# Moving half of the last layer's weight contraction to the tensor engine and rearranging the start-up work across engines

A Trainium2 kernel in raw Bass, reviewed for correctness before it was run.

## The reference

~~~python
import numpy as np
import jax
import jax.numpy as jnp
def _softmax(x, axis=-1):
    return jax.nn.softmax(x, axis=axis)
def _gelu(x):
    return jax.nn.gelu(x, approximate=True)
def _silu(x):
    return jax.nn.silu(x)
def _sigmoid(x):
    return jax.nn.sigmoid(x)
def _layernorm(x, axis=-1, eps=1e-05):
    m = jnp.mean(x, axis=axis, keepdims=True)
    v = jnp.var(x, axis=axis, keepdims=True)
    return (x - m) / jnp.sqrt(v + eps)
def _scatter_add(tgt, idx, src, axis=0):
    return tgt.at[idx].add(src)
def _segment_sum(src, seg, n):
    return jax.ops.segment_sum(src, seg, n)
kernel_name = 'mk_rec_standalone_d1_rec_r8_704400'
def setup_inputs(seed: int=0):
    np.random.seed(seed)
    _w = jnp.asarray
    def _rec_inputs():
        import jax
        import jax.numpy as jnp
        _rk = jax.random.key(seed)
        r_inputs = -0.00103678 + 1.00048 * jax.random.normal(jax.random.fold_in(_rk, 1), (512, 40, 16), jnp.float32)
        return r_inputs
    r_inputs = _rec_inputs()
    def _L0_rec_setup():
        import jax, jax.numpy as jnp
        import numpy as np
        B, M, D = (256, 40, 16)
        UNITS = [100, 100, 100]
        W_SCALE = 0.05
        key = jax.random.key(seed)
        ks = jax.random.split(key, 6)
        inputs = jax.random.normal(ks[0], (B, M, D), dtype=jnp.float32)
        W0 = jax.random.normal(ks[1], (M, M, UNITS[0]), dtype=jnp.float32) * W_SCALE
        W1 = jax.random.normal(ks[2], (M, UNITS[0], UNITS[1]), dtype=jnp.float32) * W_SCALE
        W2 = jax.random.normal(ks[3], (M, UNITS[1], UNITS[2]), dtype=jnp.float32) * W_SCALE
        b0 = jnp.zeros((UNITS[0],), dtype=jnp.float32)
        b1 = jnp.zeros((UNITS[1],), dtype=jnp.float32)
        b2 = jnp.zeros((UNITS[2],), dtype=jnp.float32)
        lin_w = jax.random.normal(ks[4], (sum(UNITS), 1), dtype=jnp.float32) * W_SCALE
        lin_b = jnp.zeros((1,), dtype=jnp.float32)
        return {'inputs': inputs, 'W0': W0, 'W1': W1, 'W2': W2, 'b0': b0, 'b1': b1, 'b2': b2, 'lin_w': lin_w, 'lin_b': lin_b}
    _L0_rec_all = _L0_rec_setup()
    _L0_rec_in = {k: v for k, v in _L0_rec_all.items() if k in ('W0', 'W1', 'W2', 'b0', 'b1', 'b2', 'lin_w', 'lin_b')}
    del _L0_rec_all
    return {'r_inputs': r_inputs, 'L0_rec_W0': _L0_rec_in['W0'], 'L0_rec_W1': _L0_rec_in['W1'], 'L0_rec_W2': _L0_rec_in['W2'], 'L0_rec_b0': _L0_rec_in['b0'], 'L0_rec_b1': _L0_rec_in['b1'], 'L0_rec_b2': _L0_rec_in['b2'], 'L0_rec_lin_w': _L0_rec_in['lin_w'], 'L0_rec_lin_b': _L0_rec_in['lin_b']}
def reference(r_inputs, L0_rec_W0, L0_rec_W1, L0_rec_W2, L0_rec_b0, L0_rec_b1, L0_rec_b2, L0_rec_lin_w, L0_rec_lin_b):
    import jax
    import jax.numpy as jnp
    def _L0_rec_ref(inputs, W0, W1, W2, b0, b1, b2, lin_w, lin_b):
        import jax, jax.numpy as jnp
        import numpy as np
        B, M, D = (256, 40, 16)
        UNITS = [100, 100, 100]
        W_SCALE = 0.05
        Ws = [W0, W1, W2]
        bs = [b0, b1, b2]
        base = inputs
        curr = base
        logit = []
        for Wk, bk in zip(Ws, bs):
            z = jnp.einsum('bid,bjd->bdij', base, curr)
            curr = jnp.einsum('bdij,ijh->bhd', z, Wk) + bk[None, :, None]
            logit.append(curr)
        pooled = jnp.sum(jnp.concatenate(logit, axis=1), axis=-1)
        out = pooled @ lin_w + lin_b
        return out
    y = _L0_rec_ref(r_inputs, L0_rec_W0, L0_rec_W1, L0_rec_W2, L0_rec_b0, L0_rec_b1, L0_rec_b2, L0_rec_lin_w, L0_rec_lin_b)
    return y
_drawn_inputs = setup_inputs
def setup_inputs(seed=0):
    import zlib
    import numpy as np
    out = dict(_drawn_inputs(seed))
    spreads = {'L0_rec_b0': (0.0, 0.1), 'L0_rec_b1': (0.0, 0.292), 'L0_rec_b2': (0.0, 0.294)}
    factors = {}
    for name, (base, spread) in spreads.items():
        noise = np.random.default_rng([zlib.crc32(name.encode()), seed]).standard_normal(out[name].shape)
        drawn = base * np.exp(spread * noise) if base else spread * noise
        out[name] = jnp.asarray(drawn.astype(out[name].dtype))
    for name, factor in factors.items():
        out[name] = (out[name] * factor).astype(out[name].dtype)
    return out
~~~

## The kernel before

This version passed the check below.

~~~python
from contextlib import ExitStack
import concourse.bass as bass
from concourse import mybir
B, M, D = 512, 40, 16
H = 100
F = M + 1
J = H + 1
T = 3
C = (F // 2 + 1) // T
K = T * F
U = D // 2
N = 2 * B
NCH = U * C
SLOTS = 2 * C
LATE = C + 2
GATHER_AT = 2
LAG = 7
BODY = 2 * C
GI = 5
NG = M // GI + 1
DR = 64
DW = F + 2 + 3 * (C - 1)
SEL = range(1, C)
W1_CUTS = (0, 2, 4, 6, NG)
SMALL = DR + H + 3 + 128 + T * (C - 1)
LOW_AT = 64
XS = LOW_AT + F + 1
WARM, WARM_2 = 30, 4
WQ_AT = (8,9)
WQ_CUTS = (0, 2, C)
GATHER = [(side, t, piece) for piece in range(2) for t in range(T) for side in range(2)]
POOL_GATHERS = [GATHER[i] for i in (4, 5, 11)]
SP_GATHERS = [g for g in GATHER if g not in POOL_GATHERS]
VP = 4
VK = M // VP
WC_CUTS = (0, 1, 3, C)
def build(nc, xa, xw, w0_pairs, w1x, w2h, small, out):
    fp32, f32r = mybir.dt.float32, mybir.dt.float32r
    ALU, ACT = mybir.AluOpType, mybir.ActivationFunctionType
    with ExitStack() as ctx:
        def sb(name, shape, dt=fp32):
            return ctx.enter_context(nc.sbuf_tensor(name, shape, dt))
        def sem(name):
            return ctx.enter_context(nc.semaphore(name))
        z_high = sb("z_high", [128, SLOTS, N], f32r)
        z_low = sb("z_low", [128, SLOTS, N], f32r)
        xb_z = sb("xb_z", [128, C, N])
        x_a = sb("x_a", [128, 2, N])
        wc_high = sb("wc_high", [128, C * J], f32r)
        wc_low = sb("wc_low", [128, C * J], f32r)
        wq_high = sb("wq_high", [128, C * J], f32r)
        wq_low = sb("wq_low", [128, C * J], f32r)
        pair_sb = sb("pair_sb", [128, 2, C * J])
        w2_d = sb("w2_d", [112, F * J])
        w1_post = sb("w1_post", [112, F * J])
        v_kh = sb("v_kh", [H, M])
        small_sb = sb("small_sb", [112, SMALL])
        select_r = sb("select_r", [XS, 128 + T * (C - 1)], f32r)
        const_sb = sb("const_sb", [1, 1])
        ones = sb("ones", [J, 1])
        warm_sb = sb("warm_sb", [128, B], mybir.dt.bfloat16)
        acc = sb("acc", [J, N])
        out_sb = sb("out_sb", [1, B])
        v_sb = small_sb[0:J, 0:DR]
        lw3_rows = small_sb[0:H, DR:DR + H]
        lw3, b2 = (small_sb[0:H, DR + H + i:DR + H + i + 1] for i in range(2))
        linb = small_sb[0:1, DR + H + 2:DR + H + 3]
        select_sb = small_sb[0:XS, DR + H + 3:]
        x_split = z_high[:, SLOTS - 1, :]
        c1_sb = [w1_post[0:J, i * N:(i + 1) * N] for i in range(2)]
        prod = w1_post[0:J, 2 * N:3 * N]
        c1_ps = [ctx.enter_context(nc.psum_tensor(f"c1_ps{i}", [128, N], fp32)) for i in range(2)]
        q_ps = [ctx.enter_context(nc.psum_tensor(f"q_ps{i}", [128, N], fp32)) for i in range(2)]
        sel_ps = dict(zip(SEL, (c1_ps[1], c1_ps[0], c1_ps[1], c1_ps[1], q_ps[0], q_ps[1])))
        const_ps = q_ps[0][0:1, 0:1]
        warm_ps = q_ps[1][:, 0:B]
        d_ps = [t[:, h * B:(h + 1) * B] for t in (q_ps[1], q_ps[0]) for h in range(2)]
        out_ps = c1_ps[0][0:1, 0:B]
        d_dram = nc.dram_tensor("d_dram", [DR, DW * J], fp32, kind="Internal")
        xb_loaded = [sem(f"xb_loaded{c}") for c in range(C)]
        xa_loaded = [sem(f"xa_loaded{i}") for i in range(2)]
        w0_loaded = sem("w0_loaded")
        w1_loaded = [sem(f"w1_loaded{i}") for i in range(len(W1_CUTS) - 1)]
        w2_loaded = [sem(f"w2_loaded{i}") for i in range(VP)]
        small_loaded, selected = sem("small_loaded"), sem("selected")
        d_stored = sem("d_stored")
        dpair_loaded = [sem(f"dpair_loaded{i}") for i in range(len(WQ_CUTS) - 1)]
        dpair_loaded_pool = [sem(f"dpair_loaded_pool{i}") for i in range(len(WQ_CUTS) - 1)]
        out_stored = sem("out_stored")
        w2_scaled, w2_scaled_pool = sem("w2_scaled"), sem("w2_scaled_pool")
        v_summed, v_copied = sem("v_summed"), sem("v_copied")
        const_done = sem("const_done")
        const_copied = sem("const_copied")
        dgroup_done, dgroup_copied = sem("dgroup_done"), sem("dgroup_copied")
        wc_sums, wc_highs, wc_ready = sem("wc_sums"), sem("wc_highs"), sem("wc_ready")
        wq_sums, wq_highs, wq_ready = sem("wq_sums"), sem("wq_highs"), sem("wq_ready")
        filled, equals_cleared = sem("filled"), sem("equals_cleared")
        z_done, high_done, low_done = sem("z_done"), sem("high_done"), sem("low_done")
        c1_done, c1_psum_free, c1_copied = sem("c1_done"), sem("c1_psum_free"), sem("c1_copied")
        z_slots_free, q_psum_free = sem("z_slots_free"), sem("q_psum_free")
        xa_high, xa_split = sem("xa_high"), sem("xa_split")
        acc_done = sem("acc_done")
        last_q_done = sem("last_q_done")
        last_done, total_done, out_ready = sem("last_done"), sem("total_done"), sem("out_ready")
        block = ctx.enter_context(nc.Block())
        def w2_piece(i):
            return w2_d[0:H, i * VK * H:(i + 1) * VK * H].rearrange("h (k g) -> h k g", g=H)
        lw3_piece = lw3_rows.unsqueeze(1).to_broadcast([H, VK, H])
        def gather_d(eng, pieces, loaded):
            for side, t, piece in pieces:
                c0 = max(WQ_CUTS[piece], 1 if side == 1 and t == 0 else 0)
                c1 = WQ_CUTS[piece + 1]
                a, b = 2 - t, 2 + T * c0
                row, column, c_step = (a, b, T) if side == 0 else (b, a, T * DW)
                src = bass.AP(tensor=d_dram, offset=(row * DW + column) * J,
                              ap=[[(DW + 1) * J, F], [c_step * J, c1 - c0], [1, J]])
                eng.dma_start(pair_sb[F * t:F * (t + 1), side, c0 * J:c1 * J].rearrange("p (c j) -> p c j", j=J), src
                              ).then_inc(loaded[piece], 16)
        @block.sync
        def _(sp):
            def load_xa(u, par):
                sp.dma_start(x_a[:, par, :], xa[:, bass.ds(u * N, N)]).then_inc(xa_loaded[par], 16)
            def load_xb(u, c):
                sp.dma_start(xb_z[:, c, :], xw[T * c:T * c + 128, bass.ds(u * N, N)]).then_inc(xb_loaded[c], 16)
            def load_w0():
                sp.dma_start(pair_sb[:, :, :], w0_pairs).then_inc(w0_loaded, 16)
            def load_w2(i):
                cols = slice(i * VK * H, (i + 1) * VK * H)
                sp.dma_start(w2_d[:, cols], w2h[:, cols]).then_inc(w2_loaded[i], 16)
            def load_w1(i):
                cols = slice(W1_CUTS[i] * GI * J, min(W1_CUTS[i + 1] * GI, F) * J)
                sp.dma_start(w1_post[:, cols], w1x[:, cols]).then_inc(w1_loaded[i], 16)
            sp.dma_start(small_sb[:, :], small).then_inc(small_loaded, 16)
            for i in range(VP):
                load_w2(i)
            load_xa(0, 0)
            load_xb(0, 0)
            for i in range(len(W1_CUTS) - 1):
                load_w1(i)
            load_w0()
            def store_d(column, i, n, rows=DR):
                sp.dma_start(d_dram[0:rows, column * J:(column + n) * J], w2_d[0:rows, i * J:(i + n) * J]
                             ).then_inc(d_stored, 16)
            load_xa(1, 1)
            sp.wait_ge(dgroup_copied, 4)
            store_d(2, 0, 4 * GI)
            store_d(F + 2, 0, T * (C - 1), 48)
            sp.wait_ge(low_done, 1)
            load_xb(1, 0)
            sp.wait_ge(dgroup_copied, NG)
            store_d(2 + 4 * GI, 4 * GI, F - 4 * GI)
            store_d(0, F - 2, 2)
            for c in range(1, C):
                if c == GATHER_AT:
                    sp.wait_ge(equals_cleared, 1)
                    sp.wait_ge(d_stored, 16 * 4)
                    gather_d(sp, SP_GATHERS, dpair_loaded)
                sp.wait_ge(low_done, c + 1)
                load_xb(1, c)
            with sp.Fori(0, U // 2 - 1) as it:
                for par in range(2):
                    u = it * 2 + (2 + par)
                    sp.wait_ge(z_done, (it * 2 + (1 + par)) * C)
                    load_xa(u, par)
                    for c in range(C):
                        sp.wait_ge(low_done, (it * 2 + (1 + par)) * C + (c + 1))
                        load_xb(u, c)
            sp.wait_ge(out_ready, 1)
            sp.dma_start(out, out_sb[:, :]).then_inc(out_stored, 16)
            sp.wait_ge(out_stored, 16)
        @block.vector
        def _(dve):
            def scale_w2(i):
                dve.wait_ge(w2_loaded[i], 16)
                nc.vector.tensor_tensor(w2_piece(i), w2_piece(i), lw3_piece, ALU.mult).then_inc(w2_scaled, 1)
            def sum_v(i, scaled, n):
                dve.wait_ge(scaled, n)
                nc.vector.tensor_reduce(out=v_kh[:, i * VK:(i + 1) * VK], in_=w2_piece(i), op=ALU.add,
                                        axis=mybir.AxisListType.X).then_inc(v_summed, 1)
            def form(it, m):
                u, c = divmod(m, C)
                dve.wait_ge(xa_loaded[u % 2], it * 16 + 16 * (u // 2 + 1))
                if m in SEL:
                    dve.wait_ge(selected, SEL.index(m) + 1)
                    x_b = sel_ps[m][0:K, :]
                else:
                    dve.wait_ge(xb_loaded[c], it * 32 + 16 * (u + (0 if c in SEL else 1)))
                    x_b = xb_z[0:K, c, :]
                nc.vector.tensor_tensor(xb_z[0:K, c, :], x_a[0:K, u % 2, :], x_b, ALU.mult).then_inc(z_done, 1)
            def split(it, m):
                c = m % C
                dve.wait_ge(high_done, it * BODY + (m + 1))
                dve.wait_ge(z_slots_free, it * BODY + (m + 1))
                nc.vector.tensor_tensor(z_low[0:K, m % SLOTS, :], xb_z[0:K, c, :],
                                        z_high[0:K, m % SLOTS, :].bitcast(fp32), ALU.subtract).then_inc(low_done, 1)
            def product(it, u):
                dve.wait_ge(z_slots_free, it * BODY + (SLOTS + C * (u + 1)))
                dve.wait_ge(c1_copied, it * 2 + (u + 1))
                dve.wait_ge(acc_done, it * 2 + (u + 1))
                nc.vector.tensor_tensor(prod, q_ps[u % 2][0:J, :], c1_sb[u % 2], ALU.mult).then_inc(q_psum_free, 1)
                dve.wait_ge(q_psum_free, it * 2 + (u + 3))
                nc.vector.tensor_tensor(acc[:, :], acc[:, :], prod, ALU.add).then_inc(acc_done, 1)
            def last_product(cols):
                nc.vector.tensor_tensor(prod[:, cols], q_ps[1][0:J, cols], c1_sb[1][:, cols],
                                        ALU.mult).then_inc(last_done, 1)
            def steps(it, m0):
                for m in range(m0, m0 + BODY):
                    if m != LATE:
                        form(it, m)
                    if m >= 20 and (m - 20) % C == 0:
                        product(it, (m - 20) // C)
                    if m > 0:
                        split(it, m - 1)
                    if m == LATE:
                        form(it, m)
            dve.wait_ge(small_loaded, 16)
            scale_w2(0)
            sum_v(0, w2_scaled, 1)
            scale_w2(1)
            sum_v(1, w2_scaled, 2)
            scale_w2(3)
            sum_v(2, w2_scaled_pool, 1)
            sum_v(3, w2_scaled, 3)
            steps(0, 0)
            with dve.Fori(0, NCH // BODY - 1) as it:
                steps(it, BODY)
            split(0, NCH - 1)
            product(0, U - 2)
            dve.wait_ge(acc_done, U)
            nc.vector.tensor_tensor(acc[:, 0:B], acc[:, 0:B], acc[:, B:N], ALU.add).then_inc(acc_done, 1)
            dve.wait_ge(c1_copied, U)
            dve.wait_ge(acc_done, U)
            dve.wait_ge(last_q_done, 1)
            last_product(slice(0, B))
            dve.wait_ge(last_done, 1)
            dve.wait_ge(acc_done, U + 1)
            nc.vector.tensor_tensor(acc[:, 0:B], acc[:, 0:B], prod[:, 0:B], ALU.add).then_inc(acc_done, 1)
            dve.wait_ge(last_q_done, 2)
            last_product(slice(B, B + B // 2))
            last_product(slice(B + B // 2, N))
        @block.scalar
        def _(act):
            def round_high(it, m):
                act.wait_ge(z_done, it * BODY + (m + 1))
                act.wait_ge(z_slots_free, it * BODY + (m + 1))
                nc.scalar.activation(z_high[0:K, m % SLOTS, :], xb_z[0:K, m % C, :], ACT.Copy).then_inc(high_done, 1)
            def copy_c1(it, u):
                act.wait_ge(c1_done, it * 2 + (u + 1))
                if u >= 1:
                    act.wait_ge(q_psum_free, it * 2 + (u + 1))
                nc.scalar.activation(c1_sb[u % 2], c1_ps[u % 2][0:J, :], ACT.Copy).then_inc(c1_copied, 1)
                act.wait_ge(c1_copied, it * 2 + (u + 1))
                act.sem_inc(c1_psum_free, 1)
            def copy_v():
                act.wait_ge(v_summed, VP)
                nc.scalar.activation(v_sb[0:H, 0:1], v_kh[:, M - 1:M], ACT.Copy)
                nc.scalar.activation(v_sb[0:H, 2:2 + M], v_kh[:, :], ACT.Copy)
                nc.scalar.activation(v_sb[0:H, F + 2:DR], v_kh[:, 0:DR - F - 2], ACT.Copy).then_inc(v_copied, 1)
            def copy_d(g):
                n = (GI if g < NG - 1 else 1) * J
                act.wait_ge(dgroup_done, g + 1)
                nc.scalar.activation(w2_d[0:DR, g * GI * J:g * GI * J + n], d_ps[g % 4][0:DR, 0:n],
                                     ACT.Copy).then_inc(dgroup_copied, 1)
            def weights_high(i, cuts, sums, high, highs):
                cols = slice(cuts[i] * J, cuts[i + 1] * J)
                act.wait_ge(sums, i + 1)
                nc.scalar.activation(high[0:K, cols], pair_sb[0:K, 0, cols], ACT.Copy).then_inc(highs, 1)
            act.wait_ge(const_done, 1)
            nc.scalar.activation(const_sb[:, :], const_ps, ACT.Identity, bias=linb,
                                 scale=float(D)).then_inc(const_copied, 1)
            nc.scalar.activation(select_r[:, :], select_sb, ACT.Copy)
            act.wait_ge(xa_loaded[0], 16)
            nc.scalar.activation(x_split[0:XS], x_a[0:XS, 0, :], ACT.Copy).then_inc(xa_high, 1)
            copy_v()
            round_high(0, 0)
            copy_d(0)
            round_high(0, 1)
            for g in range(1, 4):
                copy_d(g)
            round_high(0, 2)
            copy_d(4)
            weights_high(0, WC_CUTS, wc_sums, wc_high, wc_highs)
            copy_d(5)
            round_high(0, 3)
            copy_d(6)
            copy_d(7)
            copy_d(8)
            weights_high(1, WC_CUTS, wc_sums, wc_high, wc_highs)
            round_high(0, 4)
            weights_high(2, WC_CUTS, wc_sums, wc_high, wc_highs)
            act.wait_ge(dgroup_copied, NG)
            for m in range(5, BODY):
                if m == C:
                    act.wait_ge(z_done, C)
                    act.sem_inc(q_psum_free, 2)
                    act.sem_inc(c1_psum_free, 2)
                if m == 20 - LAG:
                    copy_c1(0, 0)
                for i in range(len(WQ_CUTS) - 1):
                    if WQ_AT[i] == m:
                        weights_high(i, WQ_CUTS, wq_sums, wq_high, wq_highs)
                round_high(0, m)
            with act.Fori(0, NCH // BODY - 1) as it:
                for m in range(BODY, 2 * BODY):
                    if (m - 20 + LAG) % C == 0:
                        copy_c1(it, (m - 20 + LAG) // C)
                    round_high(it, m)
            copy_c1(0, U - 1)
            act.wait_ge(total_done, 1)
            nc.scalar.activation(out_sb[:, :], out_ps, ACT.Identity, bias=const_sb[0:1, 0:1]).then_inc(out_ready, 1)
        @block.gpsimd
        def _(pool):
            nc.gpsimd.memset(ones[:, :], 1.0)
            nc.gpsimd.memset(warm_sb[:, :], 0.0).then_inc(filled, 1)
            nc.gpsimd.memset(acc[:, :], 0.0).then_inc(acc_done, 1)
            nc.gpsimd.sem_inc(z_slots_free, SLOTS)
            def weights(i, cuts, high, low, sums, highs, ready):
                cols = slice(cuts[i] * J, cuts[i + 1] * J)
                nc.gpsimd.tensor_tensor(pair_sb[0:K, 0, cols], pair_sb[0:K, 0, cols], pair_sb[0:K, 1, cols],
                                        ALU.add).then_inc(sums, 1)
                pool.wait_ge(highs, i + 1)
                nc.gpsimd.tensor_tensor(low[0:K, cols], pair_sb[0:K, 0, cols], high[0:K, cols].bitcast(fp32),
                                        ALU.subtract).then_inc(ready, 1)
            pool.wait_ge(small_loaded, 16)
            pool.wait_ge(w2_loaded[2], 16)
            nc.gpsimd.tensor_tensor(w2_piece(2), w2_piece(2), lw3_piece, ALU.mult).then_inc(w2_scaled_pool, 1)
            pool.wait_ge(w2_scaled_pool, 1)
            pool.wait_ge(xa_high, 1)
            nc.gpsimd.tensor_tensor(x_split[LOW_AT:XS], x_a[LOW_AT:XS, 0, :], x_split[LOW_AT:XS].bitcast(fp32),
                                    ALU.subtract).then_inc(xa_split, 1)
            pool.wait_ge(xa_split, 1)
            pool.wait_ge(w0_loaded, 16)
            for i in range(len(WC_CUTS) - 1):
                weights(i, WC_CUTS, wc_high, wc_low, wc_sums, wc_highs, wc_ready)
            pool.wait_ge(wc_ready, len(WC_CUTS) - 1)
            nc.gpsimd.memset(pair_sb[0:F, 1, 0:J], 0.0).then_inc(equals_cleared, 1)
            pool.wait_ge(d_stored, 16 * 4)
            gather_d(pool, POOL_GATHERS, dpair_loaded_pool)
            for i in range(len(WQ_CUTS) - 1):
                pool.wait_ge(dpair_loaded[i], 16 * sum(g[2] == i for g in SP_GATHERS))
                pool.wait_ge(dpair_loaded_pool[i], 16 * sum(g[2] == i for g in POOL_GATHERS))
                weights(i, WQ_CUTS, wq_high, wq_low, wq_sums, wq_highs, wq_ready)
        @block.tensor
        def _(pe):
            def chunk_products(ps, high, low, m):
                c, slot = m % C, m % SLOTS
                for k, (w, z) in enumerate(((high, z_high), (low, z_high), (high, z_low))):
                    for h in range(2):
                        last = nc.tensor.matmul(ps[0:J, h * B:(h + 1) * B], w[0:K, c * J:(c + 1) * J],
                                                z[0:K, slot, h * B:(h + 1) * B],
                                                start=(c == 0 and k == 0), stop=(c == C - 1 and k == 2))
                return last
            def last_q(m, cols):
                c, slot = m % C, m % SLOTS
                for k, (w, z) in enumerate(((wq_high, z_high), (wq_low, z_high), (wq_high, z_low))):
                    last = nc.tensor.matmul(q_ps[1][0:J, cols], w[0:K, c * J:(c + 1) * J], z[0:K, slot, cols],
                                            start=False, stop=(c == C - 1 and k == 2))
                return last
            def c1_chunk(it, m):
                u, c = divmod(m, C)
                if m == 0:
                    pe.wait_ge(z_done, SEL[1] + 1)
                if m in WC_CUTS[:-1]:
                    pe.wait_ge(wc_ready, WC_CUTS.index(m) + 1)
                pe.wait_ge(high_done, it * BODY + (m + 1))
                pe.wait_ge(low_done, it * BODY + (m + 1))
                if c == 0 and u >= 1:
                    pe.wait_ge(c1_psum_free, it * 2 + (u + 1))
                last = chunk_products(c1_ps[u % 2], wc_high, wc_low, m)
                if c == C - 1:
                    last.then_inc(c1_done, 1)
            def q_chunk(it, m):
                u, c = divmod(m, C)
                if m in WQ_CUTS[:-1]:
                    pe.wait_ge(wq_ready, WQ_CUTS.index(m) + 1)
                if c == 0:
                    pe.wait_ge(q_psum_free, it * 2 + (u + 1))
                chunk_products(q_ps[u % 2], wq_high, wq_low, m).then_inc(z_slots_free, 1)
            def select_xb(m):
                pe.wait_ge(xa_split, 1)
                for h in range(2):
                    cols = slice(h * B, (h + 1) * B)
                    last = nc.tensor.matmul(sel_ps[m][:, cols], select_r[:, T * m:T * m + 128], x_split[0:XS, cols],
                                            start=True, stop=True)
                last.then_inc(selected, 1)
            def constant():
                nc.tensor.matmul(const_ps, lw3, b2, start=True, stop=True
                                 ).then_inc(const_done, 1)
            def d_group(g):
                n = (GI if g < NG - 1 else 1) * J
                if g == 0:
                    pe.wait_ge(v_copied, 1)
                    pe.wait_ge(const_copied, 1)
                if g in W1_CUTS:
                    pe.wait_ge(w1_loaded[W1_CUTS.index(g)], 16)
                if g >= 4:
                    pe.wait_ge(dgroup_copied, g - 3)
                nc.tensor.matmul(d_ps[g % 4][0:DR, 0:n], v_sb[:, :], w1_post[0:J, g * GI * J:g * GI * J + n],
                                 start=True, stop=True).then_inc(dgroup_done, 1)
            pe.wait_ge(small_loaded, 16)
            constant()
            pe.wait_ge(filled, 1)
            for _ in range(WARM):
                nc.tensor.matmul(warm_ps, warm_sb[:, 0:128], warm_sb[:, :], start=True, stop=True)
            for _ in range(WARM_2):
                nc.tensor.matmul(warm_ps, warm_sb[:, 0:128], warm_sb[:, :], start=True, stop=True)
            select_xb(1)
            for g in range(NG):
                d_group(g)
                if g == 1:
                    select_xb(2)
                if g == 3:
                    pe.wait_ge(z_done, 2)
                    select_xb(3)
                if g == 6:
                    pe.wait_ge(z_done, 4)
                    select_xb(4)
            c1_chunk(0, 0)
            pe.wait_ge(dgroup_copied, NG)
            select_xb(5)
            select_xb(6)
            for m in range(1, LAG):
                c1_chunk(0, m)
            whole = (NCH - LAG) // BODY
            with pe.Fori(0, whole) as it:
                for m in range(LAG, LAG + BODY):
                    q_chunk(it, m - LAG)
                    c1_chunk(it, m)
            for m in range(LAG + whole * BODY, NCH):
                q_chunk(0, m - LAG)
                c1_chunk(0, m)
            for m in range(NCH - LAG, NCH - 2):
                q_chunk(0, m)
            for h in range(2):
                last_q(NCH - 2, slice(h * B, (h + 1) * B))
                last_q(NCH - 1, slice(h * B, (h + 1) * B)).then_inc(last_q_done, 1)
            pe.wait_ge(acc_done, U + 2)
            pe.wait_ge(c1_psum_free, U + 2)
            nc.tensor.matmul(out_ps, ones[:, :], acc[:, 0:B], start=True, stop=False)
            for i in range(2):
                pe.wait_ge(last_done, i + 2)
                last = nc.tensor.matmul(out_ps[:, i * B // 2:(i + 1) * B // 2], ones[:, :],
                                        prod[:, B + i * B // 2:B + (i + 1) * B // 2], start=False, stop=(i == 1))
            last.then_inc(total_done, 1)
def kernel(r_inputs, L0_rec_W0, L0_rec_W1, L0_rec_W2, L0_rec_b0, L0_rec_b1, L0_rec_b2, L0_rec_lin_w, L0_rec_lin_b):
    import numpy as np
    import concourse.bacc as bacc
    from concourse.bass_utils import run_bass_kernel_spmd
    x, w0, w1, w2, b0, b1, b2, lw, lb = (np.asarray(a) for a in (
        r_inputs, L0_rec_W0, L0_rec_W1, L0_rec_W2, L0_rec_b0, L0_rec_b1, L0_rec_b2, L0_rec_lin_w, L0_rec_lin_b))
    f = x.dtype
    xt = np.ones((F, D * B), f)
    xt[:M] = x.transpose(1, 2, 0).reshape(M, D * B)
    p = np.arange(128)
    xa = np.ascontiguousarray(xt[(p % F - p // F) % F])
    xw = np.ascontiguousarray(xt[np.arange(128 + T * (C - 1)) % F])
    full = np.zeros((F, F, J), f)
    full[:M, :M, :H] = w0
    full[M, M, :H] = b0
    full[M, M, H] = 1
    rows = np.arange(K)
    a = (rows % F - rows // F) % F
    w0_pairs = np.zeros((128, 2, C, J), f)
    for c in range(C):
        b = (rows + T * c) % F
        w0_pairs[:K, 0, c] = full[a, b]
        w0_pairs[:K, 1, c] = full[b, a]
    w0_pairs[:F, 1, 0] = 0
    w1x = np.zeros((112, F, J), f)
    w1x[:H, :M, :H] = w1.transpose(2, 0, 1)
    w1x[:H, M, H] = b1
    w1x[H, M, :H] = lw[:H, 0]
    w2h = np.zeros((112, M, H), f)
    w2h[:H] = w2.transpose(1, 0, 2)
    small = np.zeros((112, SMALL), f)
    small[:H, [1, F + 1]] = lw[H:2 * H]
    small[H, [1, F + 1]] = 1
    small[:H, DR:DR + H] = lw[2 * H:, 0]
    small[:H, DR + H] = lw[2 * H:, 0]
    small[:H, DR + H + 1] = b2
    small[0, DR + H + 2] = lb[0]
    feature = (p % F - p // F) % F
    for first, n in ((0, F), (LOW_AT, 2 * F - LOW_AT), (2 * F + 1, XS - 2 * F - 1)):
        small[first:first + n, DR + H + 3:] = feature[first:first + n, None] == np.arange(128 + T * (C - 1)) % F
    arrays = {
        "xa": xa, "xw": xw, "w0_pairs": w0_pairs.reshape(128, 2, C * J), "w1x": w1x.reshape(112, F * J),
        "w2h": w2h.reshape(112, M * H), "small": small,
    }
    nc = bacc.Bacc("TRN2", target_bir_lowering=False, num_devices=1)
    args = {n: nc.dram_tensor(n, v.shape, mybir.dt.from_np(v.dtype), kind="ExternalInput").ap()
            for n, v in arrays.items()}
    out = nc.dram_tensor("out", (1, B), mybir.dt.float32, kind="ExternalOutput").ap()
    build(nc, out=out, **args)
    r = run_bass_kernel_spmd(nc, [arrays], core_ids=[0])
    return r.results[0]["out"].reshape(B, 1)
~~~

## The change

The start-up computes v[j,i] = sum over h of W2[i,j,h]·lin_w[h]. This version splits the 40 slices: pieces 0 and 3 become one-column fp32 matmuls on the tensor engine, from a host-transposed `w2h`, and pieces 1 and 2 are multiply-and-reduce on the vector engine, which now writes `v_sb` directly. The scalar engine copies the matmul results out of PSUM and fills the repeated columns as pieces become ready. The low part of `x_split` moves from GpSimd to the vector engine, and real matmuls replace most of the warm-up ones.

~~~diff
--- before.py
+++ after.py
@@ -24,15 +24,16 @@
 W1_CUTS = (0, 2, 4, 6, NG)
 SMALL = DR + H + 3 + 128 + T * (C - 1)
 LOW_AT = 64
 XS = LOW_AT + F + 1
-WARM, WARM_2 = 30, 4
+WARM = 6
 WQ_AT = (8,9)
 WQ_CUTS = (0, 2, C)
 GATHER = [(side, t, piece) for piece in range(2) for t in range(T) for side in range(2)]
 POOL_GATHERS = [GATHER[i] for i in (4, 5, 11)]
 SP_GATHERS = [g for g in GATHER if g not in POOL_GATHERS]
 VP = 4
+V_PE, V_DVE = (0, 3), (1, 2)
 VK = M // VP
 WC_CUTS = (0, 1, 3, C)
 def build(nc, xa, xw, w0_pairs, w1x, w2h, small, out):
     fp32, f32r = mybir.dt.float32, mybir.dt.float32r
@@ -52,9 +53,8 @@
         wq_low = sb("wq_low", [128, C * J], f32r)
         pair_sb = sb("pair_sb", [128, 2, C * J])
         w2_d = sb("w2_d", [112, F * J])
         w1_post = sb("w1_post", [112, F * J])
-        v_kh = sb("v_kh", [H, M])
         small_sb = sb("small_sb", [112, SMALL])
         select_r = sb("select_r", [XS, 128 + T * (C - 1)], f32r)
         const_sb = sb("const_sb", [1, 1])
         ones = sb("ones", [J, 1])
@@ -72,8 +72,9 @@
         c1_ps = [ctx.enter_context(nc.psum_tensor(f"c1_ps{i}", [128, N], fp32)) for i in range(2)]
         q_ps = [ctx.enter_context(nc.psum_tensor(f"q_ps{i}", [128, N], fp32)) for i in range(2)]
         sel_ps = dict(zip(SEL, (c1_ps[1], c1_ps[0], c1_ps[1], c1_ps[1], q_ps[0], q_ps[1])))
         const_ps = q_ps[0][0:1, 0:1]
+        v_ps = q_ps[0][0:H, B:B + M]
         warm_ps = q_ps[1][:, 0:B]
         d_ps = [t[:, h * B:(h + 1) * B] for t in (q_ps[1], q_ps[0]) for h in range(2)]
         out_ps = c1_ps[0][0:1, 0:B]
         d_dram = nc.dram_tensor("d_dram", [DR, DW * J], fp32, kind="Internal")
@@ -86,9 +87,9 @@
         d_stored = sem("d_stored")
         dpair_loaded = [sem(f"dpair_loaded{i}") for i in range(len(WQ_CUTS) - 1)]
         dpair_loaded_pool = [sem(f"dpair_loaded_pool{i}") for i in range(len(WQ_CUTS) - 1)]
         out_stored = sem("out_stored")
-        w2_scaled, w2_scaled_pool = sem("w2_scaled"), sem("w2_scaled_pool")
+        w2_scaled, v_multiplied = sem("w2_scaled"), sem("v_multiplied")
         v_summed, v_copied = sem("v_summed"), sem("v_copied")
         const_done = sem("const_done")
         const_copied = sem("const_copied")
         dgroup_done, dgroup_copied = sem("dgroup_done"), sem("dgroup_copied")
@@ -169,14 +170,13 @@
             sp.dma_start(out, out_sb[:, :]).then_inc(out_stored, 16)
             sp.wait_ge(out_stored, 16)
         @block.vector
         def _(dve):
-            def scale_w2(i):
+            def make_v(i):
                 dve.wait_ge(w2_loaded[i], 16)
                 nc.vector.tensor_tensor(w2_piece(i), w2_piece(i), lw3_piece, ALU.mult).then_inc(w2_scaled, 1)
-            def sum_v(i, scaled, n):
-                dve.wait_ge(scaled, n)
-                nc.vector.tensor_reduce(out=v_kh[:, i * VK:(i + 1) * VK], in_=w2_piece(i), op=ALU.add,
+                dve.wait_ge(w2_scaled, V_DVE.index(i) + 1)
+                nc.vector.tensor_reduce(out=v_sb[0:H, 2 + i * VK:2 + (i + 1) * VK], in_=w2_piece(i), op=ALU.add,
                                         axis=mybir.AxisListType.X).then_inc(v_summed, 1)
             def form(it, m):
                 u, c = divmod(m, C)
                 dve.wait_ge(xa_loaded[u % 2], it * 16 + 16 * (u // 2 + 1))
@@ -213,15 +213,13 @@
                         split(it, m - 1)
                     if m == LATE:
                         form(it, m)
             dve.wait_ge(small_loaded, 16)
-            scale_w2(0)
-            sum_v(0, w2_scaled, 1)
-            scale_w2(1)
-            sum_v(1, w2_scaled, 2)
-            scale_w2(3)
-            sum_v(2, w2_scaled_pool, 1)
-            sum_v(3, w2_scaled, 3)
+            for i in V_DVE:
+                make_v(i)
+            dve.wait_ge(xa_high, 1)
+            nc.vector.tensor_tensor(x_split[LOW_AT:XS], x_a[LOW_AT:XS, 0, :], x_split[LOW_AT:XS].bitcast(fp32),
+                                    ALU.subtract).then_inc(xa_split, 1)
             steps(0, 0)
             with dve.Fori(0, NCH // BODY - 1) as it:
                 steps(it, BODY)
             split(0, NCH - 1)
@@ -250,13 +248,11 @@
                     act.wait_ge(q_psum_free, it * 2 + (u + 1))
                 nc.scalar.activation(c1_sb[u % 2], c1_ps[u % 2][0:J, :], ACT.Copy).then_inc(c1_copied, 1)
                 act.wait_ge(c1_copied, it * 2 + (u + 1))
                 act.sem_inc(c1_psum_free, 1)
-            def copy_v():
-                act.wait_ge(v_summed, VP)
-                nc.scalar.activation(v_sb[0:H, 0:1], v_kh[:, M - 1:M], ACT.Copy)
-                nc.scalar.activation(v_sb[0:H, 2:2 + M], v_kh[:, :], ACT.Copy)
-                nc.scalar.activation(v_sb[0:H, F + 2:DR], v_kh[:, 0:DR - F - 2], ACT.Copy).then_inc(v_copied, 1)
+            def copy_v(column, k0, k1):
+                src = v_ps[:, k0:k1] if k0 // VK in V_PE else v_sb[0:H, 2 + k0:2 + k1]
+                return nc.scalar.activation(v_sb[0:H, column:column + k1 - k0], src, ACT.Copy)
             def copy_d(g):
                 n = (GI if g < NG - 1 else 1) * J
                 act.wait_ge(dgroup_done, g + 1)
                 nc.scalar.activation(w2_d[0:DR, g * GI * J:g * GI * J + n], d_ps[g % 4][0:DR, 0:n],
@@ -268,11 +264,18 @@
             act.wait_ge(const_done, 1)
             nc.scalar.activation(const_sb[:, :], const_ps, ACT.Identity, bias=linb,
                                  scale=float(D)).then_inc(const_copied, 1)
             nc.scalar.activation(select_r[:, :], select_sb, ACT.Copy)
+            act.wait_ge(v_multiplied, 1)
+            copy_v(2, 0, VK)
+            copy_v(F + 2, 0, VK)
             act.wait_ge(xa_loaded[0], 16)
             nc.scalar.activation(x_split[0:XS], x_a[0:XS, 0, :], ACT.Copy).then_inc(xa_high, 1)
-            copy_v()
+            act.wait_ge(v_summed, 2)
+            copy_v(F + 2 + VK, VK, DR - F - 2)
+            act.wait_ge(v_multiplied, 2)
+            copy_v(2 + 3 * VK, 3 * VK, M)
+            copy_v(0, M - 1, M).then_inc(v_copied, 1)
             round_high(0, 0)
             copy_d(0)
             round_high(0, 1)
             for g in range(1, 4):
@@ -320,16 +323,8 @@
                                         ALU.add).then_inc(sums, 1)
                 pool.wait_ge(highs, i + 1)
                 nc.gpsimd.tensor_tensor(low[0:K, cols], pair_sb[0:K, 0, cols], high[0:K, cols].bitcast(fp32),
                                         ALU.subtract).then_inc(ready, 1)
-            pool.wait_ge(small_loaded, 16)
-            pool.wait_ge(w2_loaded[2], 16)
-            nc.gpsimd.tensor_tensor(w2_piece(2), w2_piece(2), lw3_piece, ALU.mult).then_inc(w2_scaled_pool, 1)
-            pool.wait_ge(w2_scaled_pool, 1)
-            pool.wait_ge(xa_high, 1)
-            nc.gpsimd.tensor_tensor(x_split[LOW_AT:XS], x_a[LOW_AT:XS, 0, :], x_split[LOW_AT:XS].bitcast(fp32),
-                                    ALU.subtract).then_inc(xa_split, 1)
-            pool.wait_ge(xa_split, 1)
             pool.wait_ge(w0_loaded, 16)
             for i in range(len(WC_CUTS) - 1):
                 weights(i, WC_CUTS, wc_high, wc_low, wc_sums, wc_highs, wc_ready)
             pool.wait_ge(wc_ready, len(WC_CUTS) - 1)
@@ -401,10 +396,13 @@
             constant()
             pe.wait_ge(filled, 1)
             for _ in range(WARM):
                 nc.tensor.matmul(warm_ps, warm_sb[:, 0:128], warm_sb[:, :], start=True, stop=True)
-            for _ in range(WARM_2):
-                nc.tensor.matmul(warm_ps, warm_sb[:, 0:128], warm_sb[:, :], start=True, stop=True)
+            for i in V_PE:
+                pe.wait_ge(w2_loaded[i], 16)
+                for k in range(i * VK, (i + 1) * VK):
+                    last = nc.tensor.matmul(v_ps[:, k:k + 1], w2_d[0:H, k * H:(k + 1) * H], lw3, start=True, stop=True)
+                last.then_inc(v_multiplied, 1)
             select_xb(1)
             for g in range(NG):
                 d_group(g)
                 if g == 1:
@@ -471,8 +469,10 @@
     w1x[:H, M, H] = b1
     w1x[H, M, :H] = lw[:H, 0]
     w2h = np.zeros((112, M, H), f)
     w2h[:H] = w2.transpose(1, 0, 2)
+    for i in V_PE:
+        w2h[:H, i * VK:(i + 1) * VK] = w2[i * VK:(i + 1) * VK].transpose(2, 0, 1)
     small = np.zeros((112, SMALL), f)
     small[:H, [1, F + 1]] = lw[H:2 * H]
     small[H, [1, F + 1]] = 1
     small[:H, DR:DR + H] = lw[2 * H:, 0]
~~~

## The check

The check is the build for the chip, then a run in the instruction-level simulator with its race detector on. The run must end, and the outputs must be finite and agree with the reference within bounds. The ways it can end:

A. it passes
B. a data race: two accesses to the same memory (SBUF, PSUM or DRAM) that nothing orders, a PSUM bank conflict among them
C. a semaphore race: a wait that different increments can meet, or an increment or clear that is not ordered with a wait and can change what the wait sees
D. deadlock or hang: instructions wait on each other for ever, whether the build finds the cycle, the simulator stops, or the run times out
E. NaN or inf turns up in an output or on the way
F. wrong values: finite, but they differ from the reference by more than the check allows
G. a read of memory that was never written or still holds another tile's data, or an access out of bounds
H. the build refuses the kernel: no space, an operand or instruction that the hardware rules do not allow, or a check of the builder such as low-precision accumulation
I. the chip stops the program with an error

## The review, before the run

**PSUM, the new `v_ps`.** `v_ps = q_ps[0][0:H, B:B + M]` starts at column 512, so it lies wholly in the second bank of `q_ps[0]`. `const_ps` is in the first bank and `warm_ps` is in `q_ps[1]`, so neither conflicts with it. `d_ps[3]` reuses the bank, but `d_group(0)` first waits for `v_copied`, which follows every read of `v_ps`.

The doubtful place is inside `v_ps` itself. The tensor engine writes columns 0–9, increments `v_multiplied`, waits only on `w2_loaded[3]`, then writes columns 30–39 of the same bank on partitions 0–99. After `act.wait_ge(v_multiplied, 1)` the scalar engine runs `copy_v(2, 0, VK)` and `copy_v(F + 2, 0, VK)`, both reading columns 0–9 of that bank.

No tensor-engine wait between the two pieces depends on those copies. The first wait that does is `v_copied` in `d_group(0)`; `xa_split` in `select_xb(1)` also follows them, but it too comes after piece 3. The bytes are disjoint, but bank and quadrants are the same. The Trainium skill's PSUM page says that a tensor write against another engine's read collides by bank and quadrant, whatever the columns.

Timing does not close this. `w2_loaded[3]` may already be set when piece 0 ends, and then piece 3's ten matmuls run beside the two copies. The older code always separated such pairs by bank or by a wait: `d_ps` rotates four banks, `last_q` splits at column B, and `c1_psum_free` and `q_psum_free` guard reuse.

**Written bits.** Each one-column matmul uses `start=True`, which clears bits across the bank but keeps data. No group here accumulates over several matmuls, so columns 0–9 and 30–39 keep their values. Columns 10–29 of `v_ps` are never read.

**Layout of v.** For PE pieces `w2h` holds [h, i, j], so `lhsT.T @ lw3` gives the sum over h for each j. DVE pieces keep [j, i, h] and reduce over h. Both give v[j,i].

**Columns of `v_sb`.** The copies write 2–11, 43–52, 53–63, 32–41 and 0; DVE writes 12–31. Columns 1 and 42 keep the host's `lw` values. The 53–63 copy takes k = 10..20 from `v_sb[12:23]`, all DVE data, after `v_summed` reaches 2. Coverage is complete.

**Counts.** `w2_scaled` is incremented twice and waited at 1 and 2. `v_summed` reaches 2 and is waited at 2. `v_multiplied` reaches 2 and is waited at 1 and 2. Each has one producing engine, so no different increments can meet a wait.

**Reuse of `w2_d`.** `copy_d(0)` overwrites it after the scalar engine has passed `v_summed` 2 and `v_multiplied` 2. All DVE and PE readers, and through them all four loads, are finished.

**`x_split`.** DVE waits for `xa_high`, which follows the x_a load and the `select_r` copy. Both inputs start at partition 64, so the quadrants agree. Slot 13 is rewritten only after `z_done` 14, which follows all six selections.

**Deadlock.** PE piece 0 → ACT copies → `xa_high` → DVE `xa_split` → `select_xb(1)` is a chain with no return edge. `v_copied` needs PE piece 3 and DVE pieces 1 and 2, all issued earlier. GpSimd lost only waits tied to removed work; its weight work still waits for `w0_loaded`.

**Build and numerics.** A one-column fp32 matmul already exists in `constant()`. The f32r subtract on DVE has the same form as `split`. Removing `v_kh` frees space.

The least trusted place is the wait on `v_multiplied` at 1 while piece 3 still targets that bank. The remaining uncertainty is whether the detector judges PSUM by bank or by bytes.

A 0.37, B 0.54, C 0.02, D 0.02, E 0.01, F 0.01, G 0.01, H 0.01, I 0.01

Forecast: B.

## The result

The version failed with a data race.

~~~text
PsumBankConflict: PSUM bank conflict (core 0): Activation READ(q_ps0) and the earlier PE WRITE(q_ps0) both use PSUM bank 5, partitions 0-31, and nothing orders them: the earlier instruction is PE instruction #27 and engine Activation is only synchronized with PE instructions through #17. Two engines may not access one 2048-byte PSUM bank within the same 32-partition quadrant at the same time, reads included and whether or not their bytes overlap (here partitions 0-99 on PE and 0-99 on Activation): the bank is one single-ported RAM per partition and the hardware does not arbitrate. On trn2 the NEFF runs to completion and NRT reports TRAINIUM_NC_ERROR_TYPE_PSUM_COLLISION (NRT_EXEC_COMPLETED_WITH_ERR, code 1004), a colliding read can return corrupted data and a colliding Activation or DVE write is mostly dropped; measured for every pairing of a PE write, an Activation read or write and a DVE read or write in one block, clean across quadrants and across banks. Order the two with a semaphore wait, or put them on different banks. (neuron-cc's scheduler fences such pairs, in a pass concourse does not run; Tile serializes the accesses to each PSUM bank.)
Prior Instruction I-765 :  PE Matmult out=[dt.float32@q_ps0_set+551:[[1024, 100], [1, 1]]] in=[dt.float32@small_sb_set+164:[[313, 100], [1, 1]], dt.float32@w2_d_set+3900:[[4141, 100], [1, 100]]] start_tensor_calc=True stop_tensor_calc=True tile_size=(128, 128) tile_position=(0, 0)  update:S[v_multiplied]++1
Current Instruction I-512 : ACT Activation wait:S[v_multiplied]>=1 out=[dt.float32@small_sb_set+2:[[313, 100], [1, 10]]] in=[dt.float32@q_ps0_set+512:[[1024, 100], [1, 10]], 0, 1, 0] func=ActivationFunctionType.Copy 
~~~

## The repair

A later version passed the same check. Against the failing version:

~~~diff
--- before.py
+++ after.py
@@ -73,7 +73,7 @@
         q_ps = [ctx.enter_context(nc.psum_tensor(f"q_ps{i}", [128, N], fp32)) for i in range(2)]
         sel_ps = dict(zip(SEL, (c1_ps[1], c1_ps[0], c1_ps[1], c1_ps[1], q_ps[0], q_ps[1])))
         const_ps = q_ps[0][0:1, 0:1]
-        v_ps = q_ps[0][0:H, B:B + M]
+        v_ps = dict(zip(V_PE, (q_ps[0][0:H, B:B + VK], c1_ps[0][0:H, 0:VK])))
         warm_ps = q_ps[1][:, 0:B]
         d_ps = [t[:, h * B:(h + 1) * B] for t in (q_ps[1], q_ps[0]) for h in range(2)]
         out_ps = c1_ps[0][0:1, 0:B]
@@ -250,7 +250,8 @@
                 act.wait_ge(c1_copied, it * 2 + (u + 1))
                 act.sem_inc(c1_psum_free, 1)
             def copy_v(column, k0, k1):
-                src = v_ps[:, k0:k1] if k0 // VK in V_PE else v_sb[0:H, 2 + k0:2 + k1]
+                i = k0 // VK
+                src = v_ps[i][:, k0 - i * VK:k1 - i * VK] if i in V_PE else v_sb[0:H, 2 + k0:2 + k1]
                 return nc.scalar.activation(v_sb[0:H, column:column + k1 - k0], src, ACT.Copy)
             def copy_d(g):
                 n = (GI if g < NG - 1 else 1) * J
@@ -400,7 +401,7 @@
             for i in V_PE:
                 pe.wait_ge(w2_loaded[i], 16)
                 for k in range(i * VK, (i + 1) * VK):
-                    last = nc.tensor.matmul(v_ps[:, k:k + 1], w2_d[0:H, k * H:(k + 1) * H], lw3, start=True, stop=True)
+                    last = nc.tensor.matmul(v_ps[i][:, k - i * VK:k - i * VK + 1], w2_d[0:H, k * H:(k + 1) * H], lw3, start=True, stop=True)
                 last.then_inc(v_multiplied, 1)
             select_xb(1)
             for g in range(NG):
~~~

## Which parts matter

Each of these was run through the same check:

- only the part of the repair at lines 253 to 253 (from `src = v_ps[:, k0:k1] if k0 // VK in V_PE else v_sb[0:H, 2 + k0:2 + k1]`) of the failing version: was refused by the build ("IndexError: too many indices for AP: access pattern is 1-dimensional, but 2 were indexed /   line 494, in kernel: build(nc, out=out, **args) /   line 239, in build: @block.scalar")
- only the part of the repair at lines 403 to 403 (from `last = nc.tensor.matmul(v_ps[:, k:k + 1], w2_d[0:H, k * H:(k + 1) * H]`) of the failing version: was refused by the build ("IndexError: too many indices for AP: access pattern is 1-dimensional, but 2 were indexed /   line 493, in kernel: build(nc, out=out, **args) /   line 338, in build: @block.tensor")
- the repair without its part at lines 76 to 76 (from `v_ps = q_ps[0][0:H, B:B + M]`) of the failing version: was refused by the build ("IndexError: too many indices for AP: access pattern is 1-dimensional, but 2 were indexed /   line 494, in kernel: build(nc, out=out, **args) /   line 239, in build: @block.scalar")

## Why

**The fault.** `v_ps = q_ps[0][0:H, B:B + M]` gives `v_ps` forty columns in one PSUM bank, the second half of `q_ps[0]`. The tool calls it bank 5. The tensor engine writes twenty of them in two batches, piece 0 (columns 0–9) and piece 3 (columns 30–39), both on partitions 0–99. Each batch ends with `last.then_inc(v_multiplied, 1)`.

The scalar engine does not wait for both batches. After `act.wait_ge(v_multiplied, 1)` it runs `copy_v(2, 0, VK)`, which reads columns 0–9. That wait orders it after piece 0 only.

On the tensor engine, the one wait between the two batches is `pe.wait_ge(w2_loaded[i], 16)`, a DMA semaphore. It says nothing about the copy. So piece 3's writes and the copy's read may overlap in the same bank and the same quadrants. The bytes differ, but the rule goes by bank and quadrant.

**The numbers in the message.** Counting the tensor engine's matmuls from one, `constant()` is 1, the six warm-up matmuls are 2–7, piece 0 is 8–17 and piece 3 is 18–27.
- "PE instructions through #17" is the end of piece 0, which is what the wait at 1 guarantees.
- "PE instruction #27" is the last matmul of piece 3. Its output `q_ps0_set+551` is column 512 + 39, that is k = 39.
- The reader's `q_ps0_set+512` with ten columns is piece 0, and its output `small_sb_set+2` identifies `copy_v(2, 0, VK)`.

The message names one pair. The next copy, `copy_v(F + 2, 0, VK)`, reads the same columns behind the same wait and has the same exposure.

**The repair.** The line that removes the conflict is the new `v_ps`. It keeps piece 0 in the second bank of `q_ps[0]` and moves piece 3 to `c1_ps[0][0:H, 0:VK]`. While the scalar engine reads piece 0, the tensor engine now writes another bank. This cures the fault, because the two accesses no longer share a physical bank.

The new place is free. The next writer of `c1_ps[0]` is `select_xb(2)`. It comes after `d_group(0)`, which waits for `v_copied`, and that follows the copies out of piece 3. `select_xb(1)` writes `c1_ps[1]`. The copies of piece 3 wait for `v_multiplied` 2, so they follow its writes.

The edits to `copy_v` and to the matmul line only follow the new form: `v_ps` is now a dictionary indexed by piece, with columns counted from the piece's start. The runs agree that they cannot stand without it. Either edit alone, and both without the new `v_ps`, were refused with "IndexError: too many indices for AP". Those runs stop at the build, so they show that the edits depend on the new `v_ps` and say nothing directly about the race.

**What the evidence leaves open.** A smaller repair would raise the first `v_multiplied` wait to 2 and keep one bank, at the price of the overlap (not run). The new `v_ps` line by itself was not run either. The failing run ended with this finding, and no comparison of its values is shown. In the repaired form the layout of v, the semaphore counts and the moved `x_split` work passed the check.

## On a chip

A failure is to be expected if piece 3's matmuls run beside the copy, which depends among other things on when `w2_loaded[3]` arrives. The Trainium skill's PSUM page reports that a tensor-engine write and a scalar-engine read on one bank and quadrant raise a collision error (1004) even on disjoint columns, and that colliding reads mostly return wrong data. The tool's message gives the same error and says that a colliding read can return corrupted data; this kernel itself was not run on a chip.

## The review in hindsight

The review was right and named the exact pair. The deciding step was to ask which tensor-engine wait between piece 0 and piece 3 depends on the scalar engine's copies. It answered "No tensor-engine wait between the two pieces depends on those copies." It then judged the pair by bank and quadrant instead of by column ("The bytes are disjoint, but bank and quadrants are the same") and did not accept likely timing as an ordering.

One sentence is wrong, without effect on the result. The review calls `v_copied` in `d_group(0)` "The first wait that does". In code order `select_xb(1)` comes before the `d_group` loop, and its `xa_split` wait already follows the copies through `xa_high`. So `xa_split` is the first such wait. Both come after piece 3.

The doubt left at the end, "whether the detector judges PSUM by bank or by bytes", is settled by the message: it says the rule holds "whether or not their bytes overlap".

## What to carry to other kernels

When a PSUM result is produced in batches and another engine starts reading after the first, look up the bank of every later batch. Disjoint columns of one 2 KiB bank still conflict on shared quadrants. A semaphore wait orders the reader only after the writes up to the matching increment. Check which wait separates the read from each later batch in that bank: the reader may wait for all batches, or the writer may wait for the reader before its next batch. If the next batch goes to another bank instead, check that the bank's earlier accesses are finished and that its next writer waits for the copy out of it.
